# A change to a kernel

A Trainium2 kernel in Tile. Each change is traced through the code before it is run; then its result is given, and at the end why.

## The kernel

This version passes the check below. Parts that the changes do not touch are left out, as marked.

~~~python
import math
from collections import deque
from contextlib import ExitStack
import concourse.bass as bass
import concourse.tile as tile
from concourse import mybir
from concourse._compat import with_exitstack
F32 = mybir.dt.float32
BF = mybir.dt.bfloat16
I32 = mybir.dt.int32
U16 = mybir.dt.uint16
U32 = mybir.dt.uint32
AF = mybir.ActivationFunctionType
OP = mybir.AluOpType
AX = mybir.AxisListType
DVE = mybir.EngineType.DVE
PSUM = bass.MemoryType.PSUM
DRAM = bass.MemoryType.DRAM
P = 128
D = 256
HEADS = 4
HD = 32
NE = 8
EPS = 1e-5
SLOPE = 0.01
G = 4
RING = 16
W = D + 1
AHEAD = 8
MSGS = 32
STOP = object()
@with_exitstack
def gps_kernel(ctx: ExitStack, tc: tile.TileContext, x, src, dst, wlr, bl, wq, wk, wv,
               w_out, b_out, rw, w1, b1, w2, b2, out):
    nc = tc.nc
    N = x.shape[0]
    E = src.shape[0]
    NB = (N + P - 1) // P
    tail = N - (NB - 1) * P
    EP = max(p for p in range(1, P + 1) if E % p == 0)
    EC = E // EP
    NCH = max(c for c in range(1, 6) if EC % c == 0)
    CW = EC // NCH
    NS = (E + NB * (P - 1)) // P
    groups = [(b, min(G, NB - b)) for b in range(0, NB, G)]
    falling = [(max(NB - r - G, 0), min(G, NB - r)) for r in range(0, NB, G)]
    NG = len(groups)
    NC = (NS + P - 1) // P
    FAR = 1 << 21
    def ends_by(r):
        p = 1 - math.sqrt((NB - r) * P / (NB * P)) if r < NB else 1.0
        spread = math.sqrt(E * p * (1 - p)) / P
        return int(E * p / P + r / 2 + 4.5 * math.hypot(spread, math.sqrt(r / 12)) + 2)
    due = [min(ends_by(min(r + G, NB)), NS) for r in range(0, NB, G)]
    consts = ctx.enter_context(tc.tile_pool(name="consts", bufs=1))
    dram = ctx.enter_context(tc.tile_pool(name="dram", bufs=1, space=DRAM))
    edges = dram.tile([E + P, 2], I32, name="edges")
    y_tab = [dram.tile([NB * P, D], F32, name=f"y{i}") for i in range(3)]
    z_tab = [dram.tile([NB * P, D], F32, name=f"z{i}") for i in range(3)]
    q_tab = dram.tile([P, NB * P], F32, name="q_tab")
    def rows(t, b, n):
        return t[b * P:(b + n) * P, :].rearrange("(j p) d -> p j d", p=P)
    def load_x(t, b, n):
        if b + n < NB or tail == P:
            nc.sync.dma_start(t[:, :n, :], rows(x, b, n))
            return
        nc.vector.memset(t, 0.0)
        if n > 1:
            nc.sync.dma_start(t[:, :n - 1, :], rows(x, b, n - 1))
        nc.sync.dma_start(t[:tail, n - 1, :], x[N - tail:N, :])
    def spread(t):
        return bass.AP(tensor=t.tensor, offset=t.offset,
                       ap=[[0, P], [D, t.shape[0]], [1, D]])
    diff = consts.tile([P, P], I32, name="diff")
    nc.gpsimd.iota(diff, pattern=[[1, P]], base=0, channel_multiplier=-1)
    ident = consts.tile([P, P], F32, name="ident")
    nc.vector.tensor_scalar(ident, diff, 0.0, None, op0=OP.is_equal)
    cols = consts.tile([P, P], F32, name="cols")
    nc.gpsimd.iota(cols, pattern=[[1, P]], base=0, channel_multiplier=0,
                   allow_small_or_imprecise_dtypes=True)
    ones = consts.tile([P, P], F32, name="ones")
    nc.vector.memset(ones, 1.0)
    due_sb = consts.tile([1, NG], F32, name="due_sb")
    for g in range(NG):
        nc.gpsimd.memset(due_sb[:, g:g + 1], float(due[g]))
    eps = consts.tile([P, 1], F32, name="eps")
    nc.vector.memset(eps, EPS)
    bl_sb = consts.tile([P, 3, D], F32, name="bl_sb")
    bo_sb = consts.tile([P, 1, D], F32, name="bo_sb")
    cw_sb = consts.tile([P, D], F32, name="cw_sb")
    slot_stack = ctx.enter_context(ExitStack())
    slotp = slot_stack.enter_context(tc.tile_pool(name="slotp", bufs=1, side="right"))
    where = slotp.tile([1, NS], I32, name="where")
    other = slotp.tile([1, 1], I32, name="other")
    src_of = slotp.tile([P, NC * P], I32, name="src_of")
    dst_of = slotp.tile([P, NC * P], F32, name="dst_of")
    def layer_norm(pool, o, t, n):
        st = pool.tile([P, G, nc.vector.BN_STATS_DIM], F32, name="st")
        mv = pool.tile([P, G, nc.vector.BN_AGGR_DIM], F32, name="mv")
        for j in range(n):
            nc.vector.bn_stats(st[:, j, :], t[:, j, :])
            nc.vector.bn_aggr(mv[:, j, :], st[:, j, :])
        rs = pool.tile([P, G], F32, name="rs")
        nc.scalar.activation(rs[:, :n], mv[:, :n, 1], AF.Sqrt, bias=eps)
        nc.vector.reciprocal(rs[:, :n], rs[:, :n])
        for j in range(n):
            nc.vector.tensor_scalar(o[:, j, :], t[:, j, :], mv[:, j, 0:1], rs[:, j:j + 1],
                                    op0=OP.subtract, op1=OP.mult)
    def linear(psum, bufs, pool, layer, w, hT, b, n):
        for j in range(n):
            if j % 2 == 0:
                yz = pool.tile([P, 2, 2 * D], F32, name="yz")
            p = psum.tile([P, 2 * D], F32, name="p_mm", tag="p_mm", bufs=bufs)
            for k in range(2):
                nc.tensor.matmul(p, hT[:, k, j * P:(j + 1) * P], w[:, k, :],
                                 start=(k == 0), stop=(k == 1))
            nc.scalar.copy(yz[:, j % 2, :D], p[:, :D])
            nc.vector.tensor_add(yz[:, j % 2, D:], p[:, D:], bl_sb[:, layer, :])
            if j % 2 == 1 or j == n - 1:
                m = j % 2 + 1
                nc.sync.dma_start(rows(y_tab[layer], b + j + 1 - m, m), yz[:, :m, :D])
                nc.sync.dma_start(rows(z_tab[layer], b + j + 1 - m, m), yz[:, :m, D:])
            yield
    with ExitStack() as first:
        keep = first.enter_context(tc.tile_pool(name="keep", bufs=1))
        sort = first.enter_context(tc.tile_pool(name="sort", bufs=1))
        work = first.enter_context(tc.tile_pool(name="work", bufs=2))
        psum = first.enter_context(tc.tile_pool(name="psum1", bufs=1, space=PSUM))
        blk = sort.tile([EP, EC], BF, name="blk")
        val = sort.tile([EP, EC, 2], I32, name="val")
        def blocks_of(o, t, lo):
            nc.vector.tensor_scalar(lo, t, P - 1, None, op0=OP.bitwise_and)
            nc.vector.tensor_scalar(t, t, 7, None, op0=OP.logical_shift_right)
            nc.vector.tensor_scalar(o, t, float(NB), None, op0=OP.min)
            nc.vector.scalar_tensor_tensor(t, o, float(P), lo, op0=OP.mult, op1=OP.add)
        for c in range(NCH):
            s = slice(c * CW, (c + 1) * CW)
            dst_i = work.tile([EP, CW], I32, name="dst_i", tag="t0")
            nc.sync.dma_start(dst_i, dst.rearrange("(p c) -> p c", p=EP)[:, s])
            src_i = work.tile([EP, CW], I32, name="src_i", tag="t1")
            nc.scalar.dma_start(src_i, src.rearrange("(p c) -> p c", p=EP)[:, s])
            lo = work.tile([EP, CW], I32, name="lo", tag="t2", bufs=1)
# ... lines 143 to 145 left out
        fill = sort.tile([P, 2], I32, name="fill")
# ... lines 147 to 151 left out
        nxt_i = sort.tile([EP, 1], I32, name="nxt_i")
        nc.vector.memset(nxt_i, FAR)
        nc.sync.dma_start(nxt_i[:EP - 1], dst.rearrange("(p c) -> p c", p=EP)[1:, 0:1])
        nxt = sort.tile([EP, 1], BF, name="nxt")
        nxt_lo = sort.tile([EP, 1], I32, name="nxt_lo")
        blocks_of(nxt, nxt_i, nxt_lo)
        falls = sort.tile([EP, NCH + 1], F32, name="falls")
        for c in range(NCH):
            s = slice(c * CW, min((c + 1) * CW, EC - 1))
            less = work.tile([EP, CW], BF, name="less", tag="eq")
# ... lines 162 to 165 left out
        fall = sort.tile([EP, 1], F32, name="fall")
        nc.vector.tensor_reduce(fall, falls, AX.X, OP.max)
        p_fall = psum.tile([1, 1], F32, name="p_fall", tag="p_sm")
        nc.tensor.matmul(p_fall, fall, ones[:EP, 0:1], start=True, stop=True)
        fall_i = sort.tile([1, 1], I32, name="fall_i")
# ... lines 171 to 173 left out
        def place_all():
            n_of = sort.tile([EP, NCH, NB + 1], F32, name="n_of")
            for c in range(NCH):
                for b in range(NB + 1):
                    eq = work.tile([EP, CW], BF, name="eq0", tag="eq")
# ... lines 179 to 181 left out
            n_all = sort.tile([EP, NB + 1], F32, name="n_all")
# ... lines 183 to 186 left out
            upper = sort.tile([P, P], F32, name="upper")
            nc.vector.tensor_scalar(upper, diff, 0.0, None, op0=OP.is_gt)
            p_tot = psum.tile([P, NB + 1], F32, name="p_tot", tag="p_sm")
            nc.tensor.matmul(p_tot, ones[:EP, :], n_all, start=True, stop=True)
            ends = sort.tile([EP, NB + 1], F32, name="ends_e")
            nc.vector.tensor_tensor_scan(ends, ones[:EP, :NB + 1], p_tot[:EP], 0.0,
                                         op0=OP.mult, op1=OP.add)
            base = [sort.tile([EP, NB + 1], F32, name=f"base{c}") for c in range(NCH)]
            nc.vector.tensor_sub(base[0], ends, p_tot[:EP])
            nc.vector.tensor_scalar(base[0], base[0], -1.0, None, op0=OP.add)
            p_ear = psum.tile([P, NB + 1], F32, name="p_ear", tag="p_sm")
# ... lines 198 to 201 left out
            ones_w = sort.tile([EP, CW], U16, name="ones_w")
            nc.vector.memset(ones_w, 1)
            for c in range(NCH):
                s = slice(c * CW, (c + 1) * CW)
                pos = work.tile([EP, CW], F32, name="pos", tag="t0")
                nc.vector.memset(pos, 0.0)
                for b in range(NB + 1):
                    eq = work.tile([EP, CW], U16, name="eq", tag="eq")
                    nc.vector.tensor_scalar(eq, blk[:, s], float(b), None, op0=OP.is_equal)
                    run = work.tile([EP, CW], F32, name="run", tag="t1")
# ... lines 212 to 214 left out
                at = work.tile([EP, CW], I32, name="at", tag="t2", bufs=1)
# ... lines 216 to 228 left out
        NK = (E + P - 1) // P
        first_of = sort.tile([P, 1], F32, name="first_of")
        nc.gpsimd.iota(first_of, pattern=[[0, 1]], base=0, channel_multiplier=P,
                       allow_small_or_imprecise_dtypes=True)
        first_r = sort.tile([P, NB + 1], F32, name="first_r")
        nc.gpsimd.iota(first_r, pattern=[[P, NB + 1]], base=0, channel_multiplier=0,
                       allow_small_or_imprecise_dtypes=True)
        KC = (NK + P - 1) // P
        samp_i = sort.tile([P, KC], I32, name="samp_i")
# ... lines 238 to 243 left out
        samp = sort.tile([P, KC], F32, name="samp")
        nc.vector.tensor_copy(samp, samp_i)
        p_lt = psum.tile([P, 1], F32, name="p_lt", tag="p_sm")
        for c in range(KC):
            past = work.tile([P, NB + 1], F32, name="past_s", tag="past_c")
# ... lines 249 to 251 left out
        row0 = sort.tile([NB + 1, 1], F32, name="row0")
        nc.vector.tensor_scalar(row0, p_lt[:NB + 1], -1.0, 0.0, op0=OP.add, op1=OP.max)
        nc.vector.tensor_scalar(row0, row0, float(P), None, op0=OP.mult)
        row_i = sort.tile([NB + 1, 1], I32, name="row_i")
        nc.vector.tensor_copy(row_i, row0)
        near = sort.tile([NB + 1, P, 2], I32, name="near")
# ... lines 258 to 260 left out
        start_c = sort.tile([P, 1], F32, name="start_c")
        nc.vector.memset(start_c, 0.0)
        near_lt = sort.tile([NB + 1, P], F32, name="near_lt")
# ... lines 264 to 266 left out
        turn_i = sort.tile([P, NB + 1], I32, name="turn_i")
        nc.gpsimd.iota(turn_i, pattern=[[1, NB + 1]], base=-NB, channel_multiplier=1)
        turn = sort.tile([P, NB + 1], F32, name="turn")
        nc.vector.tensor_scalar(turn, turn_i, 0.0, None, op0=OP.is_equal)
        p_st = psum.tile([P, NB + 1], F32, name="p_st", tag="p_sm")
        nc.tensor.matmul(p_st, start_c.to_broadcast([P, P]), turn, start=True, stop=True)
        starts = sort.tile([P, NB + 1], F32, name="starts")
        nc.vector.tensor_copy(starts, p_st)
        n_i = sort.tile([P, NB], I32, name="n_i")
# ... lines 276 to 278 left out
        slots = sort.tile([P, NB], F32, name="slots")
        nc.vector.tensor_copy(slots, n_i)
        ends = sort.tile([P, NB], F32, name="ends")
        nc.vector.tensor_tensor_scan(ends, ones[:, :NB], slots, 0.0, op0=OP.mult, op1=OP.add)
        shift = sort.tile([P, NB], F32, name="shift")
# ... lines 284 to 286 left out
        step = sort.tile([P, NB], F32, name="step")
        nc.vector.memset(step[:, NB - 1:], float(FAR))
        nc.vector.tensor_sub(step[:, :NB - 1], shift[:, 1:], shift[:, :NB - 1])
        p_en = psum.tile([P, P], F32, name="p_en", tag="p_sm")
        nc.tensor.transpose(p_en[:NB, :], ends, ident)
        end_c = sort.tile([NB, 1], F32, name="end_c")
        nc.vector.tensor_copy(end_c, p_en[:NB, 0:1])
        for s0 in range(0, NS, 512):
            n = min(512, NS - s0)
            nums = work.tile([NB, 512], F32, name="nums", bufs=1)
            nc.gpsimd.iota(nums, pattern=[[1, 512]], base=s0, channel_multiplier=0,
                           allow_small_or_imprecise_dtypes=True)
            past = work.tile([NB, 512], F32, name="past", bufs=1)
            nc.vector.tensor_scalar(past, nums, end_c, None, op0=OP.is_ge)
            p_blk = psum.tile([1, 512], F32, name="p_blk", tag="p_sm")
# ... lines 302 to 304 left out
        late = sort.tile([1, 2 * NG], F32, name="late")
# ... lines 306 to 314 left out
        any_late = sort.tile([1, 1], F32, name="any_late")
        nc.vector.tensor_reduce(any_late, late, AX.X, OP.max)
        nc.vector.tensor_copy(other, any_late)
        slot_no = sort.tile([P, NC], F32, name="slot_no")
        nc.gpsimd.iota(slot_no, pattern=[[P, NC]], base=0, channel_multiplier=1,
                       allow_small_or_imprecise_dtypes=True)
        for c in range(NC):
            past = work.tile([P, NB], F32, name="past_c")
            nc.vector.tensor_scalar(past, ends, slot_no[:, c:c + 1], None, op0=OP.is_le)
            of = work.tile([P, 2], F32, name="of")
# ... lines 325 to 331 left out
            of_i = work.tile([P, 1], I32, name="of_i")
# ... lines 333 to 335 left out
            got = work.tile([P, P, 2], I32, name="got")
# ... lines 337 to 339 left out
            got_f = work.tile([P, 2, P], F32, name="got_f")
# ... lines 341 to 343 left out
            for t, to in ((0, src_of), (1, dst_of)):
                p_t = psum.tile([P, P], F32, name="p_t", tag="p_mm", bufs=5)
                nc.tensor.transpose(p_t, got_f[:, t, :], ident)
                nc.vector.tensor_copy(to[:, c * P:(c + 1) * P], p_t)
        wlr0 = keep.tile([P, 2, 2 * D], F32, name="wlr0")
        nc.scalar.dma_start(wlr0, wlr[:, 0])
        wq_sb = keep.tile([P, 2, HEADS * HD], F32, name="wq_sb")
        nc.scalar.dma_start(wq_sb, wq)
        wkv_sb = keep.tile([P, 2, 2, HEADS * HD], F32, name="wkv_sb")
        nc.scalar.dma_start(wkv_sb[:, :, 0, :], wk)
        nc.scalar.dma_start(wkv_sb[:, :, 1, :], wv)
        wo_sb = keep.tile([P, D], F32, name="wo_sb")
        nc.scalar.dma_start(wo_sb, w_out)
        key = keep.tile([P, NB, P], F32, name="key")
        value = keep.tile([P, NB, P + 1], F32, name="value")
        nc.vector.memset(value[:, :, P:], 1.0)
        tops = keep.tile([P, NG], F32, name="tops")
        for g, (b, n) in enumerate(groups):
            valid = min(N - b * P, n * P)
            xt = work.tile([P, G, D], F32, name="xt")
            load_x(xt, b, n)
            layer_norm(work, xt, xt, n)
            p_tr = psum.tile([P, 2, G * P], F32, name="p_tr", tag="p_tr")
# ... lines 367 to 370 left out
            xT = work.tile([P, 2, G * P], F32, name="xT")
            nc.scalar.copy(xT[:, :, :n * P], p_tr[:, :, :n * P])
            p_k = psum.tile([P, 2 * D], F32, name="p_k", tag="p_mm", bufs=5)
# ... lines 374 to 377 left out
            p_q = psum.tile([P, 2 * D], F32, name="p_q", tag="p_mm", bufs=5)
# ... lines 379 to 381 left out
            qT = work.tile([P, G * P], F32, name="qT")
            nc.scalar.activation(qT[:, :n * P], p_q[:, :n * P], AF.Copy, scale=HD ** -0.5)
            nc.scalar.dma_start(q_tab[:, b * P:(b + n) * P], qT[:, :n * P])
            for j in range(n):
                p_kv = psum.tile([P, 2, P], F32, name="p_kv", tag="p_mm", bufs=5)
# ... lines 387 to 393 left out
        top = keep.tile([P, 1], F32, name="top")
        nc.vector.reduce_max(top, tops, axis=AX.X)
        p_top = psum.tile([P, P], F32, name="p_top", tag="p_sm")
        nc.tensor.transpose(p_top, top.to_broadcast([P, P]), ident)
        top_r = keep.tile([P, 1, P], F32, name="top_r")
        nc.vector.tensor_copy(top_r[:, 0, :], p_top)
        p_ctx = psum.tile([P, P + 1], F32, name="p_ctx", tag="p_sm")
# ... lines 401 to 410 left out
        rsum = keep.tile([P, 1], F32, name="rsum")
        nc.vector.reciprocal(rsum, p_ctx[:, P:])
        ctx_bd = keep.tile([P, P], F32, name="ctx_bd")
# ... lines 414 to 417 left out
        p_ct = psum.tile([P, P], F32, name="p_ct", tag="p_sm")
        nc.tensor.transpose(p_ct, ctx_bd, ident)
        ctx_t = keep.tile([P, P], F32, name="ctx_t")
        nc.vector.tensor_copy(ctx_t, p_ct)
        p_cw = psum.tile([P, D], F32, name="p_cw", tag="p_sm")
        nc.tensor.matmul(p_cw, ctx_t, wo_sb, start=True, stop=True)
        nc.vector.tensor_copy(cw_sb, p_cw)
    def slot(layer, s, at, to_of, msgs, work, psum):
        w = W if layer == 0 else D
        msg = msgs[s % len(msgs)]
        nc.gpsimd.indirect_dma_start(
            out=msg[:, :D], out_offset=None, in_=y_tab[layer],
            in_offset=bass.IndirectOffsetOnAxis(ap=src_of[:, s:s + 1], axis=0))
        hot = work.tile([P, P], F32, name="hot", bufs=4)
        nc.vector.tensor_scalar(hot, cols, dst_of[:, s:s + 1], None, op0=OP.is_equal)
        p = psum.tile([P, W], F32, name="p_agg", bufs=2)
        nc.tensor.matmul(p[:, :w], hot, msg[:, :w], start=True, stop=True)
        to = to_of[:, bass.ds(at, w)]
        nc.vector.tensor_add(to, to, p[:, :w])
    def addresses(s, n, held):
        _, at = nc.values_load_multi_w_load_instructions(
            where[0:1, s:min(s + AHEAD, n)], engines=[DVE], min_val=0,
            max_val=(held - 1) * W, skip_runtime_bounds_check_because="clamped above")
        return at
    def finish(layer, b, n, sums, inv, work):
        r0 = NB - b - n
        if layer == 0:
            nc.vector.tensor_scalar(inv[:, r0:r0 + n], sums[:, :n, D], 1.0, None, op0=OP.max)
            nc.vector.reciprocal(inv[:, r0:r0 + n], inv[:, r0:r0 + n])
        h = work.tile([P, G, D], F32, name="h")
        nc.sync.dma_start(h[:, :n, :], rows(z_tab[layer], b, n))
        for j in range(n):
            i = n - 1 - j
            nc.vector.scalar_tensor_tensor(h[:, j, :], sums[:, i, :D],
                                           inv[:, r0 + i:r0 + i + 1], h[:, j, :],
                                           op0=OP.mult, op1=OP.add)
        nc.vector.memset(sums if layer == 0 else sums[:, :n, :D], 0.0)
        if layer == 2:
            nc.sync.dma_start(rows(z_tab[2], b, n), h[:, :n, :])
            return None
        nc.vector.scalar_tensor_tensor(h[:, :n, :], h[:, :n, :], SLOPE, h[:, :n, :],
                                       op0=OP.mult, op1=OP.max)
        return h
    def products(layer, b, n, h, wlr12, work, psum):
        hT = work.tile([P, 2, G * P], F32, name="hT")
        for k in range(2):
            p_tr = psum.tile([P, G * P], F32, name="p_tr2", tag="p_tr", bufs=1)
            for j in range(n):
                nc.tensor.transpose(p_tr[:, j * P:(j + 1) * P], h[:, j, k * P:(k + 1) * P], ident)
            nc.scalar.copy(hT[:, k, :n * P], p_tr[:, :n * P])
            yield
        yield from linear(psum, 2, work, layer + 1, wlr12[:, layer], hT, b, n)
    def softmaxed(b, n, e):
        work, psum = e.work, e.psum
        xt = work.tile([P, G, D], F32, name="x3")
        load_x(xt, b, n)
        o = work.tile([P, G, D], F32, name="o3")
        nc.sync.dma_start(o[:, :n, :], rows(z_tab[2], b, n))
        qT = work.tile([P, G * P], F32, name="q3")
        nc.sync.dma_start(qT[:, :n * P], q_tab[:, b * P:(b + n) * P])
        yield
        nc.vector.tensor_add(xt[:, :n, :], xt[:, :n, :], bo_sb.to_broadcast([P, n, D]))
        low = work.tile([P, G], F32, name="low")
        nc.vector.tensor_reduce(low[:, :n], o[:, :n, :], AX.X, OP.max, negate=True)
        tot = work.tile([P, G], F32, name="tot")
        for j in range(n):
            ex = work.tile([P, D], F32, name="ex", bufs=1)
# ... lines 485 to 487 left out
        yield
        nc.vector.tensor_sub(low[:, :n], low[:, :n], tot[:, :n])
        for j in range(n):
            p_mix = psum.tile([P, D], F32, name="p_mix", tag="p_sm")
            nc.tensor.matmul(p_mix, qT[:, j * P:(j + 1) * P], cw_sb, start=True, stop=True)
            nc.vector.scalar_tensor_tensor(o[:, j, :], o[:, j, :], low[:, j:j + 1], p_mix,
                                           op0=OP.add, op1=OP.add)
        nc.vector.tensor_add(xt[:, :n, :], xt[:, :n, :], o[:, :n, :])
        yield
        layer_norm(work, o, xt, n)
        yield
        tT = work.tile([P, 2, G * P], F32, name="tT")
        for k in range(2):
            p_tr = psum.tile([P, G * P], F32, name="p_tr3", tag="p_tr", bufs=1)
# ... lines 502 to 504 left out
        nc.vector.tensor_add(xt[:, :n, :], xt[:, :n, :], o[:, :n, :])
        yield
        p_r = psum.tile([P, G, NE], F32, name="p_r", tag="p_sm")
# ... lines 508 to 511 left out
        lg = work.tile([P, G, NE], F32, name="lg")
        nc.vector.tensor_copy(lg[:, :n], p_r[:, :n])
        mx = work.tile([P, G, 1], F32, name="mx")
# ... lines 515 to 517 left out
        yield
        v8 = work.tile([P, G, NE], F32, name="v8")
        i8 = work.tile([P, G, NE], U32, name="i8")
# ... lines 521 to 523 left out
        i8f = work.tile([P, G, NE], F32, name="i8f")
        nc.vector.tensor_copy(i8f[:, :n], i8[:, :n])
        den = work.tile([P, G, 1], F32, name="den")
# ... lines 527 to 529 left out
        comb = work.tile([P, G, NE], F32, name="comb")
        pick = work.tile([P, G, NE], F32, name="pick")
# ... lines 532 to 538 left out
        yield
        p_c = psum.tile([G * NE, P], F32, name="p_c", tag="p_sm")
        nc.tensor.transpose(p_c[:n * NE], comb[:, :n].rearrange("p j e -> p (j e)"), ident)
        combT = work.tile([G * NE, P], F32, name="combT")
        nc.vector.tensor_copy(combT[:n * NE], p_c[:n * NE])
        for j in range(n):
            p_b = psum.tile([P, D], F32, name="p_b", tag="p_sm")
            nc.tensor.matmul(p_b, combT[:n * NE], e.b2[:n * NE, j, :], start=True, stop=True)
            nc.vector.tensor_add(xt[:, j, :], xt[:, j, :], p_b)
        e.made[b] = xt, tT, comb
    def experts(b, n, e):
        work, psum = e.work, e.psum
        xt, tT, comb = e.made.pop(b)
        for i in range(NE):
            hT = work.tile([P, 2, G * P], F32, name="hT3")
            for m in range(2):
                p_h = psum.tile([P, G * P], F32, name="p_h", tag="p_mm", bufs=2)
                for k in range(2):
                    nc.tensor.matmul(p_h[:, :n * P], e.w1[:, i, k, m * P:(m + 1) * P],
                                     tT[:, k, :n * P], start=(k == 0), stop=(k == 1))
                nc.scalar.activation(hT[:, m, :n * P], p_h[:, :n * P], AF.Gelu,
                                     bias=e.b1[:, i, m:m + 1])
                yield
            for j in range(n):
                p_y = psum.tile([P, D], F32, name="p_y", bufs=2)
                for m in range(2):
                    nc.tensor.matmul(p_y, hT[:, m, j * P:(j + 1) * P], e.w2[:, i, m, :],
                                     start=(m == 0), stop=(m == 1))
                nc.vector.scalar_tensor_tensor(xt[:, j, :], p_y, comb[:, j, i:i + 1], xt[:, j, :],
                                               op0=OP.mult, op1=OP.add)
                if j % 2 == 1 or j == n - 1:
                    yield
        if b + n < NB or tail == P:
            nc.sync.dma_start(rows(out, b, n), xt[:, :n, :])
        else:
            if n > 1:
                nc.sync.dma_start(rows(out, b, n - 1), xt[:, :n - 1, :])
            nc.sync.dma_start(out[N - tail:N, :], xt[:tail, n - 1, :])
    class Experts:
        def __init__(self, big, work, psum):
            self.work, self.psum, self.made = work, psum, {}
            self.w1 = big.tile([P, NE, 2, D], F32, name="w1_sb")
            self.w2 = big.tile([P, NE, 2, D], F32, name="w2_sb")
            self.rw = big.tile([P, 2, NE], F32, name="rw_sb")
            nc.scalar.dma_start(self.rw, rw)
            self.b1 = big.tile([P, NE, 2], F32, name="b1_sb")
            nc.scalar.dma_start(self.b1, b1)
            self.b2 = big.tile([G * NE, G, D], F32, name="b2_sb")
            nc.vector.memset(self.b2, 0.0)
            for j in range(G):
                nc.scalar.dma_start(self.b2[j * NE:(j + 1) * NE, j, :], b2)
            for e in range(NE):
                nc.scalar.dma_start(self.w1[:, e], w1[:, e])
                nc.scalar.dma_start(self.w2[:, e], w2[:, e])
    def open_pool(stack, name, **kw):
        return stack.enter_context(tc.tile_pool(name=name, **{"bufs": 1, **kw}))
    def take_messages(lists, n):
        msgs = [lists.tile([P, W], F32, name=f"msg{i}") for i in range(n)]
        for msg in msgs:
            nc.vector.memset(msg[:, D:], 1.0)
        return msgs
    def one_by_one():
        with ExitStack() as stack:
            aggp = open_pool(stack, "agg")
            agg = aggp.tile([P, NB * W], F32, name="agg")
            aggv = agg.rearrange("p (b w) -> p b w", w=W)
            inv = aggp.tile([P, NB], F32, name="inv")
            nc.vector.memset(agg, 0.0)
            nc.vector.tensor_scalar(where, where, float(W), None, op0=OP.mult)
            with ExitStack() as inner:
                lists = open_pool(inner, "lists")
                work = open_pool(inner, "work2", bufs=2)
                psum = open_pool(inner, "psum2", space=PSUM)
                wlr12 = lists.tile([P, 2, 2, 2 * D], F32, name="wlr12")
                nc.sync.dma_start(wlr12, wlr[:, 1:])
                msgs = take_messages(lists, 8)
                for layer in range(3):
                    for s in range(NS):
                        if s % AHEAD == 0:
                            at = addresses(s, NS, NB)
                        slot(layer, s, at[s % AHEAD], agg, msgs, work, psum)
                    for b, n in falling:
                        r0 = NB - b - n
                        h = finish(layer, b, n, aggv[:, r0:r0 + n], inv, work)
                        if layer < 2:
                            for _ in products(layer, b, n, h, wlr12, work, psum):
                                pass
            with ExitStack() as inner:
                e = Experts(open_pool(inner, "big"), open_pool(inner, "work3", bufs=2),
                            open_pool(inner, "psum3", space=PSUM))
                for b, n in falling:
                    for _ in softmaxed(b, n, e):
                        pass
                    for _ in experts(b, n, e):
                        pass
    def on_the_way():
        with ExitStack() as stack:
            lists = open_pool(stack, "lists_w")
            work = open_pool(stack, "work_w", bufs=2)
            psum = open_pool(stack, "psum_w", space=PSUM)
            ring = lists.tile([P, RING * W], F32, name="ring")
            rings = ring.rearrange("p (b w) -> p b w", w=W)
            inv = lists.tile([P, NB], F32, name="inv_w")
            nc.vector.memset(ring, 0.0)
            nc.vector.tensor_scalar(where, where, RING - 1, None, op0=OP.bitwise_and)
            nc.vector.tensor_scalar(where, where, float(W), None, op0=OP.mult)
            wlr12 = lists.tile([P, 2, 2, 2 * D], F32, name="wlr12_w")
            nc.sync.dma_start(wlr12, wlr[:, 1:])
            msgs = take_messages(lists, MSGS)
            e = Experts(lists, work, psum)
            for layer in range(3):
                heads, tails, credit = deque(), deque(), 0.0
                def advance():
                    if layer < 2:
                        if heads and next(heads[0], STOP) is STOP:
                            heads.popleft()
                        return
                    if tails and next(tails[0], STOP) is STOP:
                        tails.popleft()
                    if heads and len(tails) < 2:
                        if next(heads[0][0], STOP) is STOP:
                            tails.append(experts(*heads.popleft()[1], e))
                g = 0
                for s in range(due[-1]):
                    if s % AHEAD == 0:
                        at = addresses(s, due[-1], RING)
                    slot(layer, s, at[s % AHEAD], ring, msgs, work, psum)
                    while g < NG and due[g] == s + 1:
                        b, n = falling[g]
                        i = (g * G) % RING
                        h = finish(layer, b, n, rings[:, i:i + n], inv, work)
                        heads.append(products(layer, b, n, h, wlr12, work, psum) if layer < 2
                                     else (softmaxed(b, n, e), (b, n)))
                        g += 1
                    advance()
                while heads or tails:
                    advance()
# ... lines 676 to 680 left out
    slot_stack.close()
def arrange(i):
    import numpy as np
    a = {k: np.asarray(v) for k, v in i.items()}
    def halves(w):
        return np.ascontiguousarray(np.swapaxes(w.reshape(2, P, *w.shape[1:]), 0, 1))
    gnn = [[a[f"L0_gnn_{t}{n}"] for t in ("Wl", "bl", "Wr")] for n in range(3)]
# ... lines 688 to 707 left out
def kernel(**inputs):
    import concourse.bacc as bacc
    from concourse.bass_utils import run_bass_kernel_spmd
    arrays = arrange(inputs)
    nc = bacc.Bacc("TRN2", target_bir_lowering=False, num_devices=1)
    args = [nc.dram_tensor(f"in_{k}", v.shape, mybir.dt.from_np(v.dtype), kind="ExternalInput").ap()
            for k, v in arrays.items()]
    out = nc.dram_tensor("out", arrays["x"].shape, F32, kind="ExternalOutput").ap()
    with tile.TileContext(nc) as tc:
        gps_kernel(tc, *args, out)
    r = run_bass_kernel_spmd(nc, [{f"in_{k}": v for k, v in arrays.items()}], core_ids=[0])
    return r.results[0]["out"]
~~~

## The check

Each version is built for the chip and then run in the instruction-level simulator with its race detector on. The run must end, and the outputs must be finite and agree with the reference within bounds. A version can fail by a data race, a semaphore race, a deadlock, NaN or inf, wrong values, a read of memory that it has not written, or a refusal by the build. The simulator fills memory that was never written with NaN and refuses most reads of bytes that still belong to an earlier tile. Tile gives a tile its slot at its first write; tiles of one tag take their slots in the order in which the code first writes them, while other ready work may be reordered; a deadlock over slots is found when the kernel is built.

## Change 1, to the kernel above

~~~diff
--- before.py
+++ after.py
@@ -28,7 +28,7 @@
 W = D + 1
 AHEAD = 8
 MSGS = 32
-STOP = object()
+SHARE = (1.2, 1.2, 1.05)
 @with_exitstack
 def gps_kernel(ctx: ExitStack, tc: tile.TileContext, x, src, dst, wlr, bl, wq, wk, wv,
                w_out, b_out, rw, w1, b1, w2, b2, out):
@@ -107,6 +107,14 @@
             nc.vector.tensor_scalar(o[:, j, :], t[:, j, :], mv[:, j, 0:1], rs[:, j:j + 1],
                                     op0=OP.subtract, op1=OP.mult)
     def linear(psum, bufs, pool, layer, w, hT, b, n):
+        yz, late = None, None
+        def evict(j, yz, p):
+            nc.scalar.copy(yz[:, j % 2, :D], p[:, :D])
+            nc.vector.tensor_add(yz[:, j % 2, D:], p[:, D:], bl_sb[:, layer, :])
+            if j % 2 == 1 or j == n - 1:
+                m = j % 2 + 1
+                nc.sync.dma_start(rows(y_tab[layer], b + j + 1 - m, m), yz[:, :m, :D])
+                nc.sync.dma_start(rows(z_tab[layer], b + j + 1 - m, m), yz[:, :m, D:])
         for j in range(n):
             if j % 2 == 0:
                 yz = pool.tile([P, 2, 2 * D], F32, name="yz")
@@ -114,13 +122,12 @@
             for k in range(2):
                 nc.tensor.matmul(p, hT[:, k, j * P:(j + 1) * P], w[:, k, :],
                                  start=(k == 0), stop=(k == 1))
-            nc.scalar.copy(yz[:, j % 2, :D], p[:, :D])
-            nc.vector.tensor_add(yz[:, j % 2, D:], p[:, D:], bl_sb[:, layer, :])
-            if j % 2 == 1 or j == n - 1:
-                m = j % 2 + 1
-                nc.sync.dma_start(rows(y_tab[layer], b + j + 1 - m, m), yz[:, :m, :D])
-                nc.sync.dma_start(rows(z_tab[layer], b + j + 1 - m, m), yz[:, :m, D:])
-            yield
+            if late:
+                evict(*late)
+            late = j, yz, p
+            yield 1.75
+        evict(*late)
+        yield 0.0
     with ExitStack() as first:
         keep = first.enter_context(tc.tile_pool(name="keep", bufs=1))
         sort = first.enter_context(tc.tile_pool(name="sort", bufs=1))
@@ -439,13 +446,11 @@
             where[0:1, s:min(s + AHEAD, n)], engines=[DVE], min_val=0,
             max_val=(held - 1) * W, skip_runtime_bounds_check_because="clamped above")
         return at
-    def finish(layer, b, n, sums, inv, work):
+    def finish(layer, b, n, sums, inv, work, h):
         r0 = NB - b - n
         if layer == 0:
             nc.vector.tensor_scalar(inv[:, r0:r0 + n], sums[:, :n, D], 1.0, None, op0=OP.max)
             nc.vector.reciprocal(inv[:, r0:r0 + n], inv[:, r0:r0 + n])
-        h = work.tile([P, G, D], F32, name="h")
-        nc.sync.dma_start(h[:, :n, :], rows(z_tab[layer], b, n))
         for j in range(n):
             i = n - 1 - j
             nc.vector.scalar_tensor_tensor(h[:, j, :], sums[:, i, :D],
@@ -465,7 +470,7 @@
             for j in range(n):
                 nc.tensor.transpose(p_tr[:, j * P:(j + 1) * P], h[:, j, k * P:(k + 1) * P], ident)
             nc.scalar.copy(hT[:, k, :n * P], p_tr[:, :n * P])
-            yield
+            yield 0.9
         yield from linear(psum, 2, work, layer + 1, wlr12[:, layer], hT, b, n)
     def softmaxed(b, n, e):
         work, psum = e.work, e.psum
@@ -475,8 +480,10 @@
         nc.sync.dma_start(o[:, :n, :], rows(z_tab[2], b, n))
         qT = work.tile([P, G * P], F32, name="q3")
         nc.sync.dma_start(qT[:, :n * P], q_tab[:, b * P:(b + n) * P])
-        yield
+        yield 0.0
+        yield 0.0
         nc.vector.tensor_add(xt[:, :n, :], xt[:, :n, :], bo_sb.to_broadcast([P, n, D]))
+        yield 0.0
         low = work.tile([P, G], F32, name="low")
         nc.vector.tensor_reduce(low[:, :n], o[:, :n, :], AX.X, OP.max, negate=True)
         tot = work.tile([P, G], F32, name="tot")
@@ -485,48 +492,69 @@
             nc.scalar.activation(ex, o[:, j, :], AF.Exp, bias=low[:, j:j + 1],
                                  accum_out=tot[:, j:j + 1])
         nc.scalar.activation(tot[:, :n], tot[:, :n], AF.Ln)
-        yield
-        nc.vector.tensor_sub(low[:, :n], low[:, :n], tot[:, :n])
+        p_mix = None
+        for j in range(n + 1):
+            if j:
+                if j == 1:
+                    yield 0.0
+                    nc.vector.tensor_sub(low[:, :n], low[:, :n], tot[:, :n])
+                i = j - 1
+                nc.vector.scalar_tensor_tensor(o[:, i, :], o[:, i, :], low[:, i:i + 1], p_mix,
+                                               op0=OP.add, op1=OP.add)
+            if j < n:
+                p_mix = psum.tile([P, D], F32, name="p_mix", tag="p_sm")
+                nc.tensor.matmul(p_mix, qT[:, j * P:(j + 1) * P], cw_sb, start=True, stop=True)
+                yield 0.45
+        nc.vector.tensor_add(xt[:, :n, :], xt[:, :n, :], o[:, :n, :])
+        yield 0.0
+        st = work.tile([P, G, nc.vector.BN_STATS_DIM], F32, name="st")
+        mv = work.tile([P, G, nc.vector.BN_AGGR_DIM], F32, name="mv")
         for j in range(n):
-            p_mix = psum.tile([P, D], F32, name="p_mix", tag="p_sm")
-            nc.tensor.matmul(p_mix, qT[:, j * P:(j + 1) * P], cw_sb, start=True, stop=True)
-            nc.vector.scalar_tensor_tensor(o[:, j, :], o[:, j, :], low[:, j:j + 1], p_mix,
-                                           op0=OP.add, op1=OP.add)
-        nc.vector.tensor_add(xt[:, :n, :], xt[:, :n, :], o[:, :n, :])
-        yield
-        layer_norm(work, o, xt, n)
-        yield
+            nc.vector.bn_stats(st[:, j, :], xt[:, j, :])
+            nc.vector.bn_aggr(mv[:, j, :], st[:, j, :])
+        rs = work.tile([P, G], F32, name="rs")
+        nc.scalar.activation(rs[:, :n], mv[:, :n, 1], AF.Sqrt, bias=eps)
+        yield 0.0
+        nc.vector.reciprocal(rs[:, :n], rs[:, :n])
+        for j in range(n):
+            nc.vector.tensor_scalar(o[:, j, :], xt[:, j, :], mv[:, j, 0:1], rs[:, j:j + 1],
+                                    op0=OP.subtract, op1=OP.mult)
+        yield 0.0
         tT = work.tile([P, 2, G * P], F32, name="tT")
         for k in range(2):
             p_tr = psum.tile([P, G * P], F32, name="p_tr3", tag="p_tr", bufs=1)
             for j in range(n):
                 nc.tensor.transpose(p_tr[:, j * P:(j + 1) * P], o[:, j, k * P:(k + 1) * P], ident)
             nc.scalar.copy(tT[:, k, :n * P], p_tr[:, :n * P])
+            yield 0.9
         nc.vector.tensor_add(xt[:, :n, :], xt[:, :n, :], o[:, :n, :])
-        yield
+        yield 0.0
         p_r = psum.tile([P, G, NE], F32, name="p_r", tag="p_sm")
         for j in range(n):
             for k in range(2):
                 nc.tensor.matmul(p_r[:, j, :], tT[:, k, j * P:(j + 1) * P], e.rw[:, k, :],
                                  start=(k == 0), stop=(k == 1))
+        yield 2.0
         lg = work.tile([P, G, NE], F32, name="lg")
         nc.vector.tensor_copy(lg[:, :n], p_r[:, :n])
         mx = work.tile([P, G, 1], F32, name="mx")
         nc.vector.tensor_reduce(mx[:, :n, 0], lg[:, :n], AX.X, OP.max)
         nc.vector.tensor_sub(lg[:, :n], lg[:, :n], mx[:, :n].to_broadcast([P, n, NE]))
         nc.scalar.activation(lg[:, :n], lg[:, :n], AF.Exp)
-        yield
+        yield 0.0
         v8 = work.tile([P, G, NE], F32, name="v8")
         i8 = work.tile([P, G, NE], U32, name="i8")
         for j in range(n):
             nc.vector.max(v8[:, j, :], lg[:, j, :])
             nc.vector.max_index(i8[:, j, :], v8[:, j, :], lg[:, j, :])
+        yield 0.0
         i8f = work.tile([P, G, NE], F32, name="i8f")
         nc.vector.tensor_copy(i8f[:, :n], i8[:, :n])
         den = work.tile([P, G, 1], F32, name="den")
         nc.vector.tensor_add(den[:, :n], v8[:, :n, 0:1], v8[:, :n, 1:2])
         nc.vector.reciprocal(den[:, :n], den[:, :n])
         nc.vector.tensor_mul(v8[:, :n, 0:2], v8[:, :n, 0:2], den[:, :n].to_broadcast([P, n, 2]))
+        yield 0.0
         comb = work.tile([P, G, NE], F32, name="comb")
         pick = work.tile([P, G, NE], F32, name="pick")
         nums = cols[:, :NE].rearrange("p (o e) -> p o e", o=1)
@@ -536,47 +564,108 @@
             nc.vector.tensor_mul(t[:, :n], t[:, :n],
                                  v8[:, :n, i:i + 1].to_broadcast([P, n, NE]))
         nc.vector.tensor_add(comb[:, :n], comb[:, :n], pick[:, :n])
-        yield
         p_c = psum.tile([G * NE, P], F32, name="p_c", tag="p_sm")
         nc.tensor.transpose(p_c[:n * NE], comb[:, :n].rearrange("p j e -> p (j e)"), ident)
+        yield 0.3
         combT = work.tile([G * NE, P], F32, name="combT")
         nc.vector.tensor_copy(combT[:n * NE], p_c[:n * NE])
-        for j in range(n):
-            p_b = psum.tile([P, D], F32, name="p_b", tag="p_sm")
-            nc.tensor.matmul(p_b, combT[:n * NE], e.b2[:n * NE, j, :], start=True, stop=True)
-            nc.vector.tensor_add(xt[:, j, :], xt[:, j, :], p_b)
-        e.made[b] = xt, tT, comb
-    def experts(b, n, e):
-        work, psum = e.work, e.psum
-        xt, tT, comb = e.made.pop(b)
-        for i in range(NE):
-            hT = work.tile([P, 2, G * P], F32, name="hT3")
-            for m in range(2):
-                p_h = psum.tile([P, G * P], F32, name="p_h", tag="p_mm", bufs=2)
-                for k in range(2):
-                    nc.tensor.matmul(p_h[:, :n * P], e.w1[:, i, k, m * P:(m + 1) * P],
-                                     tT[:, k, :n * P], start=(k == 0), stop=(k == 1))
-                nc.scalar.activation(hT[:, m, :n * P], p_h[:, :n * P], AF.Gelu,
-                                     bias=e.b1[:, i, m:m + 1])
-                yield
-            for j in range(n):
-                p_y = psum.tile([P, D], F32, name="p_y", bufs=2)
-                for m in range(2):
-                    nc.tensor.matmul(p_y, hT[:, m, j * P:(j + 1) * P], e.w2[:, i, m, :],
-                                     start=(m == 0), stop=(m == 1))
-                nc.vector.scalar_tensor_tensor(xt[:, j, :], p_y, comb[:, j, i:i + 1], xt[:, j, :],
-                                               op0=OP.mult, op1=OP.add)
-                if j % 2 == 1 or j == n - 1:
-                    yield
+        p_b = None
+        for j in range(n + 1):
+            if j:
+                nc.vector.tensor_add(xt[:, j - 1, :], xt[:, j - 1, :], p_b)
+            if j < n:
+                p_b = psum.tile([P, D], F32, name="p_b", tag="p_sm")
+                nc.tensor.matmul(p_b, combT[:n * NE], e.b2[:n * NE, j, :], start=True, stop=True)
+                yield 0.45
+        e.made.append((b, n, xt, tT, comb))
+        yield 0.0
+    def store(b, n, xt):
         if b + n < NB or tail == P:
             nc.sync.dma_start(rows(out, b, n), xt[:, :n, :])
         else:
             if n > 1:
                 nc.sync.dma_start(rows(out, b, n - 1), xt[:, :n - 1, :])
             nc.sync.dma_start(out[N - tail:N, :], xt[:tail, n - 1, :])
+    def expert_steps(e):
+        work, psum = e.work, e.psum
+        before, late, head, stored = [], [], None, None
+        def go_on():
+            nonlocal head
+            if head is None and e.ready and not e.made and not stored:
+                head = softmaxed(*e.ready.popleft(), e)
+            if head is None:
+                return -1.0
+            cost = next(head, None)
+            if cost is None:
+                head = None
+                return 0.0
+            return cost
+        def weigh():
+            while late:
+                p, xt, comb, i, j0, m = late.pop(0)
+                for j in range(j0, j0 + m):
+                    nc.vector.scalar_tensor_tensor(xt[:, j, :], p[:, j - j0, :], comb[:, j, i:i + 1],
+                                                   xt[:, j, :], op0=OP.mult, op1=OP.add)
+        def outer(half):
+            cost = 0.0
+            if before:
+                hT, b, n, xt, comb, i = before[0]
+                j0, m = 2 * half, min(2, n - 2 * half)
+                if m > 0:
+                    p = psum.tile([P, 2, D], F32, name="p_y", bufs=2)
+                    for j in range(j0, j0 + m):
+                        for k in range(2):
+                            nc.tensor.matmul(p[:, j - j0, :], hT[:, k, j * P:(j + 1) * P],
+                                             e.w2[:, i, k, :], start=(k == 0), stop=(k == 1))
+                    late.append((p, xt, comb, i, j0, m))
+                    cost = 0.9 * m
+                if half == 1:
+                    before.pop(0)
+            return cost
+        while True:
+            while not e.made:
+                cost = go_on()
+                if cost >= 0:
+                    yield cost
+                    continue
+                if before:
+                    for half in range(2):
+                        cost = outer(half)
+                        yield cost
+                        weigh()
+                    store(*stored)
+                    stored = None
+                elif e.last:
+                    return
+                else:
+                    yield -1.0
+            b, n, xt, tT, comb = e.made.popleft()
+            for i in range(NE):
+                hT = work.tile([P, 2, G * P], F32, name="hT3")
+                for m in range(2):
+                    p_h = psum.tile([P, G * P], F32, name="p_h", tag="p_mm", bufs=2)
+                    for k in range(2):
+                        nc.tensor.matmul(p_h[:, :n * P], e.w1[:, i, k, m * P:(m + 1) * P],
+                                         tT[:, k, :n * P], start=(k == 0), stop=(k == 1))
+                    nc.scalar.activation(hT[:, m, :n * P], p_h[:, :n * P], AF.Gelu,
+                                         bias=e.b1[:, i, m:m + 1])
+                    yield 0.43 * n
+                    weigh()
+                    cost = outer(m)
+                    yield cost
+                    weigh()
+                    if i == 0 and m == 1 and stored:
+                        store(*stored)
+                        stored = None
+                    cost = go_on()
+                    if cost > 0:
+                        yield cost
+                before.append((hT, b, n, xt, comb, i))
+            stored = b, n, xt
     class Experts:
         def __init__(self, big, work, psum):
-            self.work, self.psum, self.made = work, psum, {}
+            self.work, self.psum = work, psum
+            self.ready, self.made, self.last = deque(), deque(), False
             self.w1 = big.tile([P, NE, 2, D], F32, name="w1_sb")
             self.w2 = big.tile([P, NE, 2, D], F32, name="w2_sb")
             self.rw = big.tile([P, 2, NE], F32, name="rw_sb")
@@ -619,18 +708,19 @@
                         slot(layer, s, at[s % AHEAD], agg, msgs, work, psum)
                     for b, n in falling:
                         r0 = NB - b - n
-                        h = finish(layer, b, n, aggv[:, r0:r0 + n], inv, work)
+                        h = work.tile([P, G, D], F32, name="h")
+                        nc.sync.dma_start(h[:, :n, :], rows(z_tab[layer], b, n))
+                        finish(layer, b, n, aggv[:, r0:r0 + n], inv, work, h)
                         if layer < 2:
                             for _ in products(layer, b, n, h, wlr12, work, psum):
                                 pass
             with ExitStack() as inner:
                 e = Experts(open_pool(inner, "big"), open_pool(inner, "work3", bufs=2),
                             open_pool(inner, "psum3", space=PSUM))
-                for b, n in falling:
-                    for _ in softmaxed(b, n, e):
-                        pass
-                    for _ in experts(b, n, e):
-                        pass
+                e.ready.extend(falling)
+                e.last = True
+                for _ in expert_steps(e):
+                    pass
     def on_the_way():
         with ExitStack() as stack:
             lists = open_pool(stack, "lists_w")
@@ -646,33 +736,69 @@
             nc.sync.dma_start(wlr12, wlr[:, 1:])
             msgs = take_messages(lists, MSGS)
             e = Experts(lists, work, psum)
+            stack.enter_context(tc.manual_schedule())
+            last = due[-1]
             for layer in range(3):
-                heads, tails, credit = deque(), deque(), 0.0
-                def advance():
+                w = W if layer == 0 else D
+                hots, sums, zs, jobs = {}, {}, {}, deque()
+                at = ()
+                def make_hot(s):
+                    hot = work.tile([P, P], F32, name="hot", bufs=6)
+                    nc.vector.tensor_scalar(hot, cols, dst_of[:, s:s + 1], None, op0=OP.is_equal)
+                    hots[s] = hot
+                def add(s):
+                    nonlocal at
+                    if s % AHEAD == 0:
+                        at = addresses(s, last, RING)
+                    to = ring[:, bass.ds(at[s % AHEAD], w)]
+                    nc.vector.tensor_add(to, to, sums.pop(s)[:, :w])
+                def complete(g):
+                    b, n = falling[g]
+                    i = (g * G) % RING
+                    h = finish(layer, b, n, rings[:, i:i + n], inv, work, zs.pop(g))
                     if layer < 2:
-                        if heads and next(heads[0], STOP) is STOP:
-                            heads.popleft()
-                        return
-                    if tails and next(tails[0], STOP) is STOP:
-                        tails.popleft()
-                    if heads and len(tails) < 2:
-                        if next(heads[0][0], STOP) is STOP:
-                            tails.append(experts(*heads.popleft()[1], e))
-                g = 0
-                for s in range(due[-1]):
-                    if s % AHEAD == 0:
-                        at = addresses(s, due[-1], RING)
-                    slot(layer, s, at[s % AHEAD], ring, msgs, work, psum)
-                    while g < NG and due[g] == s + 1:
-                        b, n = falling[g]
-                        i = (g * G) % RING
-                        h = finish(layer, b, n, rings[:, i:i + n], inv, work)
-                        heads.append(products(layer, b, n, h, wlr12, work, psum) if layer < 2
-                                     else (softmaxed(b, n, e), (b, n)))
+                        jobs.append(products(layer, b, n, h, wlr12, work, psum))
+                    else:
+                        e.ready.append((b, n))
+                if layer == 2:
+                    jobs.append(expert_steps(e))
+                credit, g = 0.0, 0
+                for s in range(2):
+                    make_hot(s)
+                for s in range(last + 2):
+                    if s < last:
+                        nc.gpsimd.indirect_dma_start(
+                            out=msgs[s % MSGS][:, :D], out_offset=None, in_=y_tab[layer],
+                            in_offset=bass.IndirectOffsetOnAxis(ap=src_of[:, s:s + 1], axis=0))
+                        if s + 2 < last:
+                            make_hot(s + 2)
+                        p = psum.tile([P, W], F32, name="p_agg", bufs=2)
+                        nc.tensor.matmul(p[:, :w], hots.pop(s), msgs[s % MSGS][:, :w],
+                                         start=True, stop=True)
+                        sums[s] = p
+                    if 1 <= s <= last:
+                        add(s - 1)
+                    for i, d in enumerate(due):
+                        if d - 12 == s or (s == 0 and d < 12):
+                            b, n = falling[i]
+                            zs[i] = work.tile([P, G, D], F32, name="h", bufs=3)
+                            nc.sync.dma_start(zs[i][:, :n, :], rows(z_tab[layer], b, n))
+                    while g < NG and due[g] + 1 == s:
+                        complete(g)
                         g += 1
-                    advance()
-                while heads or tails:
-                    advance()
+                    credit = min(credit + SHARE[layer], 4.0)
+                    while jobs and credit > 0:
+                        cost = next(jobs[0], None)
+                        if cost is None:
+                            jobs.popleft()
+                        elif cost < 0:
+                            break
+                        else:
+                            credit -= cost
+                e.last = True
+                while jobs:
+                    if next(jobs[0], None) is None:
+                        jobs.popleft()
     with tc.If(nc.values_load(other[0:1, 0:1], min_val=0, max_val=1,
                               skip_runtime_bounds_check_because="a flag") > 0) as chosen:
         one_by_one()
~~~

### Trace

1. The diff, hunk by hunk.
- Constants: `STOP` goes, `SHARE` comes.
- `linear`: eviction of `p` (tag `p_mm`) into `yz` is delayed by one trip; yields carry costs.
- `finish`: `h` is passed in already loaded.
- `products`: yields a cost.
- `softmaxed`: reads of `p_mix` and `p_b` (tag `p_sm`) move one trip later, the layer norm is inlined, the result goes to the deque `e.made`.
- `experts` becomes `store` and `expert_steps`; `p_y` grows to `[P, 2, D]`.
- `Experts`: new fields `ready`, `made`, `last`.
- `one_by_one`: loads `h` itself, sets `e.last = True`, drains `expert_steps`.
- `on_the_way`: `tc.manual_schedule()`, `hot` with 6 slots, `h` with 3, `p_agg` read one trip late, `complete(g)` at `due[g] + 1`, jobs run on credit, `e.last = True`.

2. PSUM banks in `psum_w`. `p_agg` is 257 × 4 = 1028 B, 2 banks. `p_tr` 1, `p_mm` 2, `p_sm` 1. `p_y` is now 2 × 256 × 4 = 2048 B, exactly one bank, times 2. The sum is 8 of 8, so it fits. SBUF grows by 4 KiB for `h` and 1 KiB for `hot`; the total depends on `NS`, which is not printed.

3. Two groups in one `p_y` bank: does the second `start` spoil the first? The Trainium skill, "PSUM — Partial Sum Buffer", states that a first matmul clears the bits of the bank but not the data, and that matmuls start and complete in program order. `for k in range(2)` sits inside `for j`, so group `j0` has both its matmuls done before group `j0 + 1` starts. Its sum stays readable for `weigh`.

4. `linear` with `bufs` 2 and n = 4. j=0 writes p0. j=1 writes p1, then evicts p0. j=2 needs p0's slot, whose readers were issued in the trip before; it evicts p1 and stores the first `yz`. j=3 evicts p2 into the second `yz`. The trailing `evict(*late)` handles p3 and its two DMAs. `late = j, yz, p` keeps the right `yz`. The caller in the first phase lies in lines left out.

5. The single `p_sm` slot. In the `p_mix` loop, trip j reads the old `p_mix` under `if j:` before `if j < n:` writes the new one; trip n only reads. `low - tot` is issued at `j == 1`, ahead of the loop's first use of `low[:, 0:1]`. The `p_b` loop has the same shape. `go_on` starts a head only under `head is None`, so no second head can claim the slot between a write and its read.

6. The slot loop. `hot` has s, s+1 and s+2 live, 3 of 6. `p_agg`: trip s writes p(s) while p(s−1) is unread, and p(s−2) was added in trip s−1: 2 of 2. Trip `last` adds slot `last − 1`; trip `last + 1` satisfies `due[g] + 1 == s` for the last group. `complete(g)` now follows `add(due[g])`, one add more than before. Whether that slot could alias the ring position of group g is decided by the `late` test in lines left out.

7. Slots of `h`. `zs[i]` is written at `due[i] − 12`, or at s = 0, always before `zs.pop(g)` at `due[g] + 1`. It is released after the transposes of `products`. A fourth live tile needs `due[i] − due[i−3]` below about 14. The spacing depends on E and NB, so a deadlock here is possible only on sparse graphs and cannot be counted.

8. `expert_steps` from `one_by_one`, with `ready` full and `last` true. Group A's head runs to `e.made.append`. During A's eight experts `go_on` is called 16 times. B's head starts only under `not stored`, so for a later group the `x3` load comes after `store(*stored)` at `i == 0 and m == 1`; `x3`, `tT` and `comb` have at most two live tiles. `hT3`: tile i is written while `before` holds i−1, and i−2 was popped at `half == 1`. At the end `before` is drained, `store` runs, and `elif e.last: return` ends the generator. Every group is stored on this branch.

9. `expert_steps` from `on_the_way`: what is `e.last` at its first step? The line `e.last = True` has the same indentation as `for s in range(last + 2):`, so it belongs to the body of `for layer in range(3):`. `e` is built once, before that loop, and nothing sets the field back. It is true from the end of layer 0 onward.

10. Layer 2, s = 0, by hand. `jobs` holds `expert_steps(e)`. `complete` has not run, because `due[0] + 1 == 0` is impossible: `ends_by` adds 2 to non-negative terms. So `e.ready` and `e.made` are empty. `credit = min(0.0 + 1.05, 4.0)` is positive and `next(jobs[0], None)` runs. `while not e.made:` is entered. `go_on` finds `e.ready` empty, `head` stays `None`, and it returns −1.0. `if before:` is false. `elif e.last: return` fires instead of `yield -1.0`. The caller gets `None` and executes `jobs.popleft()`.

11. The rest of layer 2. Each `complete(g)` writes `z_tab[2]` and does `e.ready.append((b, n))`, but no job remains to read `e.ready`. The closing `while jobs:` finds an empty deque. `softmaxed` is called only from `go_on`, and `store`, which holds the only printed DMAs into `out`, only from `expert_steps`. On this branch no instruction that writes `out` is traced at all. Nothing reads unwritten bytes on the chip side and nothing waits on the missing work, so the run ends, with `out` holding the simulator's NaN fill.

12. Which branch runs? `one_by_one` runs under `other > 0`, and `other` is the maximum of `late`, whose computation is left out. The printed `ends_by` adds a margin of 4.5 spreads to the expected end of each group, which makes `on_the_way` the intended path for ordinary inputs and `one_by_one` the fallback. The call of `on_the_way` itself is in lines 676 to 680, left out.

13. Weighing. The early return in step 10 happens while the program is traced, so it holds on every schedule whenever `on_the_way` is the branch taken. The `h` slots of step 7 and the extra add of step 6 are only possible faults and depend on unprinted sizes. A pass would need the flag `other` to select the fallback. The expected result is a build that succeeds, a run that ends without a race, and an output that was never written and is compared as NaN.

Verdict before the run: it produces NaN or inf (chance of passing: 6 in 100).

### Result

The version produced NaN or inf.

~~~text
output 0 (12500, 256): relative error nan (under 2e-2 is asked for); farthest at (0, 0): nan for -9.732139587402344; 3200000 of 3200000 elements are not finite
~~~

## Trying a fix

Steps 9 to 11 found it: `e.last`, set after layer 0, ends `expert_steps` at layer 2's first step. Hence all 3200000 elements of output 0 (12500 × 256) are nan against -9.732139587402344 at (0, 0). The flag must wait for layer 2's slots.

~~~diff
--- before.py
+++ after.py
@@ -796,5 +796,5 @@
                         else:
                             credit -= cost
-                e.last = True
+                e.last = layer == 2
                 while jobs:
                     if next(jobs[0], None) is None:
~~~

In layer 2 the flag stays false until its slot loop ends, so an idle `expert_steps` yields -1.0 and survives; the closing drain stores every group. New risk: heads and experts on this branch are traced for the first time, so their tiles now take SBUF and their slots matter. PSUM counts to 8 of 8 banks, and `x3`, `tT`, `comb` and `hT3` to two live each. The extra add before `complete` stays a small risk. Chance of passing: 88 in 100.

The patched version passed the check.

The pass confirms the cause for this branch; no chip ran the patched version. The patch cures the fault, adds no order and gives up nothing of the change. Moving the line below the layer loop would be too late for layer 2's drain. Two phrases of the forecast need correction. "The closing drain stores every group": groups queued earlier can be stored within the slot loop. "Traced for the first time" holds only for their changed form: the kernel before the change traced heads and experts here too.

## Why change 1 failed

The rule comes from the code: `expert_steps` ends at `elif e.last: return`, so `e.last` must not be true at a step where the generator has nothing left to work on while groups are still to be queued. Before the change no flag existed: `advance` merely skipped empty deques, and `while heads or tails` drained them. In `one_by_one` the flag is harmless because `e.ready.extend(falling)` precedes it. A chip would be harmed too, since the failing program holds no write to `out` on this branch.

The trace in hindsight. Steps 9 and 10 decided it: the indentation of `e.last = True` and the hand run of layer 2 at s = 0.

Step 1 is false on one field: `made` is not new in `Experts`. It was a dictionary before the change and is a deque after it.

Step 6 is false for the last group: "follows `add(due[g])`, one add more than before". At s = `last` + 1, `if 1 <= s <= last` skips the add, so the final one is `last` − 1, as before.

Step 7 is false for layer 2: "released after the transposes of `products`" holds only under `if layer < 2`; in layer 2 the last reader of `h` is the DMA into `z_tab[2]` in `finish`.

Step 12 inferred the branch from `ends_by`, with `late` left out; the patch touches `on_the_way` alone and turned the result, so that branch ran. The extra add of step 6 and the three `h` slots of step 7 stand unchanged in the patched version, so neither fails the check at these sizes.

To carry over. When a change adds an "input is finished" flag to an object built outside a loop, check the loop level at which the flag is set and its value at every step, the first included, at which the consumer generator can find its input empty. A generator that returns early while the kernel is traced drops its instructions, the output stores included, and this can pass without a build error.
